# Pacing of the record scatters in the gpsimd queue of the sort phase

A Trainium2 kernel in raw Bass, reviewed for correctness before it was run.

## The reference

~~~python
import numpy as np
import jax
import jax.numpy as jnp
def _softmax(x, axis=-1):
    return jax.nn.softmax(x, axis=axis)
def _gelu(x):
    return jax.nn.gelu(x, approximate=True)
def _silu(x):
    return jax.nn.silu(x)
def _sigmoid(x):
    return jax.nn.sigmoid(x)
def _layernorm(x, axis=-1, eps=1e-05):
    m = jnp.mean(x, axis=axis, keepdims=True)
    v = jnp.var(x, axis=axis, keepdims=True)
    return (x - m) / jnp.sqrt(v + eps)
def _scatter_add(tgt, idx, src, axis=0):
    return tgt.at[idx].add(src)
def _segment_sum(src, seg, n):
    return jax.ops.segment_sum(src, seg, n)
kernel_name = 'mk_gnn_resnorm_d2_gnn_r8_443f5c'
def setup_inputs(seed: int=0):
    np.random.seed(seed)
    _w = jnp.asarray
    def _rec_inputs():
        import jax
        import jax.numpy as jnp
        _gk = jax.random.key(seed)
        x = -0.000202 + 1 * jax.random.normal(jax.random.fold_in(_gk, 1), (12500, 128), jnp.float32)
        src = jax.random.randint(jax.random.fold_in(_gk, 2), (200000,), 0, 12500, jnp.int32)
        dst = jax.random.randint(jax.random.fold_in(_gk, 3), (200000,), 0, 12500, jnp.int32)
        _o = jnp.argsort(dst, stable=True)
        src = src[_o]
        dst = dst[_o]
        edge_attr_16 = 0.000254156 + 0.999948 * jax.random.normal(jax.random.fold_in(_gk, 11), (200000, 16), jnp.float32)
        edge_type_9 = jax.random.randint(jax.random.fold_in(_gk, 13), (200000,), 0, 9, jnp.int32)
        return (x, src, dst, edge_attr_16, edge_type_9)
    x, src, dst, edge_attr_16, edge_type_9 = _rec_inputs()
    def _L0_gnn_setup():
        import jax, jax.numpy as jnp
        import numpy as np
        NUM_EDGE_TYPES = 8
        HIDDEN = 128
        N_NODES = 6250
        N_EDGES = 75000
        def _gru_cell(x, h, W_ih, W_hh, b_ih, b_hh):
            H = h.shape[-1]
            gi = x @ W_ih.T + b_ih
            gh = h @ W_hh.T + b_hh
            i_r, i_z, i_n = (gi[:, :H], gi[:, H:2 * H], gi[:, 2 * H:])
            h_r, h_z, h_n = (gh[:, :H], gh[:, H:2 * H], gh[:, 2 * H:])
            r = jax.nn.sigmoid(i_r + h_r)
            z = jax.nn.sigmoid(i_z + h_z)
            n = jnp.tanh(i_n + r * h_n)
            return (1.0 - z) * n + z * h
        key = jax.random.key(seed)
        ks = jax.random.split(key, 10)
        H = HIDDEN
        h = jax.random.normal(ks[0], (N_NODES, H), dtype=jnp.float32)
        edge_index = jax.random.randint(ks[1], (2, N_EDGES), 0, N_NODES, dtype=jnp.int32)
        edge_type = jax.random.randint(ks[2], (N_EDGES,), 0, NUM_EDGE_TYPES + 1, dtype=jnp.int32)
        s = 1.0 / np.sqrt(H)
        W_msg = jax.random.uniform(ks[3], (H, H), jnp.float32, -s, s)
        b_msg = jax.random.uniform(ks[4], (H,), jnp.float32, -s, s)
        edge_embed = jax.random.normal(ks[5], (NUM_EDGE_TYPES + 1, H), dtype=jnp.float32)
        W_ih = jax.random.uniform(ks[6], (3 * H, H), jnp.float32, -s, s)
        W_hh = jax.random.uniform(ks[7], (3 * H, H), jnp.float32, -s, s)
        b_ih = jax.random.uniform(ks[8], (3 * H,), jnp.float32, -s, s)
        b_hh = jax.random.uniform(ks[9], (3 * H,), jnp.float32, -s, s)
        return {'h': h, 'edge_index': edge_index, 'edge_type': edge_type, 'num_nodes': N_NODES, 'W_msg': W_msg, 'b_msg': b_msg, 'edge_embed': edge_embed, 'W_ih': W_ih, 'W_hh': W_hh, 'b_ih': b_ih, 'b_hh': b_hh}
    _L0_gnn_all = _L0_gnn_setup()
    _L0_gnn_in = {k: v for k, v in _L0_gnn_all.items() if k in ('W_msg', 'b_msg', 'edge_embed', 'W_ih', 'W_hh', 'b_ih', 'b_hh')}
    del _L0_gnn_all
    def _L1_gnn_setup():
        import jax, jax.numpy as jnp
        import numpy as np
        N, E, H, DE = (6250, 100000, 128, 16)
        BN_EPS = 1e-05
        def _bn_eval(h, g, b, rm, rv):
            return g * (h - rm) * jax.lax.rsqrt(rv + BN_EPS) + b
        def _gin_layer(x, ei, ea, p, concat):
            enc_w, enc_b, w1, b1, g, be, rm, rv, w2, b2 = p
            ee = ea @ enc_w + enc_b
            src = x[ei[1]]
            h = jnp.concatenate([src, ee], axis=1) if concat else src + ee
            agg = jax.ops.segment_sum(h, ei[0], num_segments=x.shape[0])
            h = agg @ w1 + b1
            h = jax.nn.relu(_bn_eval(h, g, be, rm, rv))
            return h @ w2 + b2
        key = jax.random.key(seed)
        ks = jax.random.split(key, 32)
        d = {'x': jax.random.normal(ks[0], (N, H), jnp.float32), 'edge_index': jax.random.randint(ks[1], (2, E), 0, N, jnp.int64 if jax.config.jax_enable_x64 else jnp.int32), 'edge_attr': jax.random.normal(ks[2], (E, DE), jnp.float32), 'self_loop_index': 0, 'self_loop_type': 1, 'enc_w0': jax.random.normal(ks[3], (DE, H), jnp.float32) * 0.1, 'enc_b0': jax.random.normal(ks[4], (H,), jnp.float32) * 0.1, 'w1_0': jax.random.normal(ks[5], (H, 2 * H), jnp.float32) * 0.05, 'b1_0': jax.random.normal(ks[6], (2 * H,), jnp.float32) * 0.05, 'g0': jax.random.normal(ks[7], (2 * H,), jnp.float32), 'be0': jax.random.normal(ks[8], (2 * H,), jnp.float32) * 0.1, 'rm0': jax.random.normal(ks[9], (2 * H,), jnp.float32) * 0.1, 'rv0': jax.random.uniform(ks[10], (2 * H,), jnp.float32, 0.5, 1.5), 'w2_0': jax.random.normal(ks[11], (2 * H, H), jnp.float32) * 0.05, 'b2_0': jax.random.normal(ks[12], (H,), jnp.float32) * 0.05, 'enc_w': jax.random.normal(ks[13], (2, DE, H), jnp.float32) * 0.1, 'enc_b': jax.random.normal(ks[14], (2, H), jnp.float32) * 0.1, 'w1': jax.random.normal(ks[15], (2, 2 * H, 2 * H), jnp.float32) * 0.05, 'b1': jax.random.normal(ks[16], (2, 2 * H), jnp.float32) * 0.05, 'g': jax.random.normal(ks[17], (2, 2 * H), jnp.float32), 'be': jax.random.normal(ks[18], (2, 2 * H), jnp.float32) * 0.1, 'rm': jax.random.normal(ks[19], (2, 2 * H), jnp.float32) * 0.1, 'rv': jax.random.uniform(ks[20], (2, 2 * H), jnp.float32, 0.5, 1.5), 'w2': jax.random.normal(ks[21], (2, 2 * H, H), jnp.float32) * 0.05, 'b2': jax.random.normal(ks[22], (2, H), jnp.float32) * 0.05}
        return d
    _L1_gnn_all = _L1_gnn_setup()
    _L1_gnn_in = {k: v for k, v in _L1_gnn_all.items() if k in ('enc_w0', 'enc_b0', 'w1_0', 'b1_0', 'g0', 'be0', 'rm0', 'rv0', 'w2_0', 'b2_0', 'enc_w', 'enc_b', 'w1', 'b1', 'g', 'be', 'rm', 'rv', 'w2', 'b2')}
    del _L1_gnn_all
    return {'x': x, 'src': src, 'dst': dst, 'edge_attr_16': edge_attr_16, 'edge_type_9': edge_type_9, 'L0_gnn_W_msg': _L0_gnn_in['W_msg'], 'L0_gnn_b_msg': _L0_gnn_in['b_msg'], 'L0_gnn_edge_embed': _L0_gnn_in['edge_embed'], 'L0_gnn_W_ih': _L0_gnn_in['W_ih'], 'L0_gnn_W_hh': _L0_gnn_in['W_hh'], 'L0_gnn_b_ih': _L0_gnn_in['b_ih'], 'L0_gnn_b_hh': _L0_gnn_in['b_hh'], 'L1_gnn_enc_w0': _L1_gnn_in['enc_w0'], 'L1_gnn_enc_b0': _L1_gnn_in['enc_b0'], 'L1_gnn_w1_0': _L1_gnn_in['w1_0'], 'L1_gnn_b1_0': _L1_gnn_in['b1_0'], 'L1_gnn_g0': _L1_gnn_in['g0'], 'L1_gnn_be0': _L1_gnn_in['be0'], 'L1_gnn_rm0': _L1_gnn_in['rm0'], 'L1_gnn_rv0': _L1_gnn_in['rv0'], 'L1_gnn_w2_0': _L1_gnn_in['w2_0'], 'L1_gnn_b2_0': _L1_gnn_in['b2_0'], 'L1_gnn_enc_w': _L1_gnn_in['enc_w'], 'L1_gnn_enc_b': _L1_gnn_in['enc_b'], 'L1_gnn_w1': _L1_gnn_in['w1'], 'L1_gnn_b1': _L1_gnn_in['b1'], 'L1_gnn_g': _L1_gnn_in['g'], 'L1_gnn_be': _L1_gnn_in['be'], 'L1_gnn_rm': _L1_gnn_in['rm'], 'L1_gnn_rv': _L1_gnn_in['rv'], 'L1_gnn_w2': _L1_gnn_in['w2'], 'L1_gnn_b2': _L1_gnn_in['b2']}
def reference(x, src, dst, edge_attr_16, edge_type_9, L0_gnn_W_msg, L0_gnn_b_msg, L0_gnn_edge_embed, L0_gnn_W_ih, L0_gnn_W_hh, L0_gnn_b_ih, L0_gnn_b_hh, L1_gnn_enc_w0, L1_gnn_enc_b0, L1_gnn_w1_0, L1_gnn_b1_0, L1_gnn_g0, L1_gnn_be0, L1_gnn_rm0, L1_gnn_rv0, L1_gnn_w2_0, L1_gnn_b2_0, L1_gnn_enc_w, L1_gnn_enc_b, L1_gnn_w1, L1_gnn_b1, L1_gnn_g, L1_gnn_be, L1_gnn_rm, L1_gnn_rv, L1_gnn_w2, L1_gnn_b2):
    import jax
    import jax.numpy as jnp
    def _L0_gnn_ref(h, edge_index, edge_type, num_nodes, W_msg, b_msg, edge_embed, W_ih, W_hh, b_ih, b_hh):
        import jax, jax.numpy as jnp
        import numpy as np
        NUM_EDGE_TYPES = 8
        HIDDEN = 128
        N_NODES = 6250
        N_EDGES = 75000
        def _gru_cell(x, h, W_ih, W_hh, b_ih, b_hh):
            H = h.shape[-1]
            gi = x @ W_ih.T + b_ih
            gh = h @ W_hh.T + b_hh
            i_r, i_z, i_n = (gi[:, :H], gi[:, H:2 * H], gi[:, 2 * H:])
            h_r, h_z, h_n = (gh[:, :H], gh[:, H:2 * H], gh[:, 2 * H:])
            r = jax.nn.sigmoid(i_r + h_r)
            z = jax.nn.sigmoid(i_z + h_z)
            n = jnp.tanh(i_n + r * h_n)
            return (1.0 - z) * n + z * h
        src = edge_index[0]
        dst = edge_index[1]
        src_h = h[src] @ W_msg.T + b_msg
        emb = edge_embed[jnp.clip(edge_type, 0, NUM_EDGE_TYPES)]
        msg = src_h + emb
        messages = jax.ops.segment_sum(msg, dst, num_segments=num_nodes)
        h_new = _gru_cell(messages, h[:num_nodes], W_ih, W_hh, b_ih, b_hh)
        result = jnp.zeros_like(h).at[:num_nodes].set(h_new)
        return result
    def _L1_gnn_ref(x, edge_index, edge_attr, self_loop_index, self_loop_type, enc_w0, enc_b0, w1_0, b1_0, g0, be0, rm0, rv0, w2_0, b2_0, enc_w, enc_b, w1, b1, g, be, rm, rv, w2, b2):
        import jax, jax.numpy as jnp
        import numpy as np
        N, E, H, DE = (6250, 100000, 128, 16)
        BN_EPS = 1e-05
        def _bn_eval(h, g, b, rm, rv):
            return g * (h - rm) * jax.lax.rsqrt(rv + BN_EPS) + b
        def _gin_layer(x, ei, ea, p, concat):
            enc_w, enc_b, w1, b1, g, be, rm, rv, w2, b2 = p
            ee = ea @ enc_w + enc_b
            src = x[ei[1]]
            h = jnp.concatenate([src, ee], axis=1) if concat else src + ee
            agg = jax.ops.segment_sum(h, ei[0], num_segments=x.shape[0])
            h = agg @ w1 + b1
            h = jax.nn.relu(_bn_eval(h, g, be, rm, rv))
            return h @ w2 + b2
        n = x.shape[0]
        loops = jnp.arange(n, dtype=edge_index.dtype)
        ei = jnp.concatenate([edge_index, jnp.stack([loops, loops])], axis=1)
        sl_attr = jnp.zeros((n, edge_attr.shape[1]), edge_attr.dtype)
        sl_attr = sl_attr.at[:, self_loop_index].set(jnp.asarray(self_loop_type, edge_attr.dtype))
        ea = jnp.concatenate([edge_attr, sl_attr], axis=0)
        p0 = (enc_w0, enc_b0, w1_0, b1_0, g0, be0, rm0, rv0, w2_0, b2_0)
        h = jax.nn.relu(_gin_layer(x, ei, ea, p0, concat=False))
        for i in range(2):
            pi = tuple((a[i] for a in (enc_w, enc_b, w1, b1, g, be, rm, rv, w2, b2)))
            h = _gin_layer(h, ei, ea, pi, concat=True)
            if i < 1:
                h = jax.nn.relu(h)
        return h
    edge_index = jnp.stack([src, dst])
    x = _layernorm(x + _L0_gnn_ref(x, edge_index, edge_type_9, 12500, L0_gnn_W_msg, L0_gnn_b_msg, L0_gnn_edge_embed, L0_gnn_W_ih, L0_gnn_W_hh, L0_gnn_b_ih, L0_gnn_b_hh), axis=-1)
    x = _layernorm(x + _L1_gnn_ref(x, edge_index, edge_attr_16, 0, 1, L1_gnn_enc_w0, L1_gnn_enc_b0, L1_gnn_w1_0, L1_gnn_b1_0, L1_gnn_g0, L1_gnn_be0, L1_gnn_rm0, L1_gnn_rv0, L1_gnn_w2_0, L1_gnn_b2_0, L1_gnn_enc_w, L1_gnn_enc_b, L1_gnn_w1, L1_gnn_b1, L1_gnn_g, L1_gnn_be, L1_gnn_rm, L1_gnn_rv, L1_gnn_w2, L1_gnn_b2), axis=-1)
    return x
_drawn_inputs = setup_inputs
def setup_inputs(seed=0):
    import zlib
    import numpy as np
    out = dict(_drawn_inputs(seed))
    spreads = {}
    factors = {'L0_gnn_W_msg': 3.723,
     'L0_gnn_W_hh': 7.959,
     'L0_gnn_b_ih': 7.31,
     'L0_gnn_b_hh': 33.428,
     'L1_gnn_enc_w0': 3.347,
     'L1_gnn_b1_0': 6.456,
     'L1_gnn_be0': 3.437,
     'L1_gnn_rm0': 3.897,
     'L1_gnn_b2_0': 3.073,
     'L1_gnn_b1': 8.0,
     'L1_gnn_be': 8.0,
     'L1_gnn_rm': 7.074,
     'L1_gnn_b2': 8.0}
    for name, (base, spread) in spreads.items():
        noise = np.random.default_rng([zlib.crc32(name.encode()), seed]).standard_normal(out[name].shape)
        drawn = base * np.exp(spread * noise) if base else spread * noise
        out[name] = jnp.asarray(drawn.astype(out[name].dtype))
    for name, factor in factors.items():
        out[name] = (out[name] * factor).astype(out[name].dtype)
    return out
~~~

## The kernel before

This version passed the check below.

Parts that the change does not touch are left out, as marked.

~~~python
import concourse.bass as bass
from concourse import mybir
from concourse.alu_op_type import AluOpType as ALU
from contextlib import ExitStack
F32 = mybir.dt.float32
BF16 = mybir.dt.bfloat16
F16 = mybir.dt.float16
F32R = mybir.dt.float32r
U16 = mybir.dt.uint16
U8 = mybir.dt.uint8
I32 = mybir.dt.int32
ACT = mybir.ActivationFunctionType
X = mybir.AxisListType.X
P = 128
N = 12500
NB = 98
NP = NB * P
NX = NP + P
E = 200000
C = 1563
RW = 20
SKEW = 41
EPS = 1e-5
PADS = 0
GT = 4
GB = 7
NGR = NB // GB
J = 15
ND = NB * J
JX = J
XD = 4 * JX
QS0 = 16 * JX - 2
K = 7
TS = [(K + 1) // 2, K // 2]
TO = [0, TS[0]]
LT = TS[0]
LR = 6
NS = NB * K
TRASH = ND + NS
CP = 1564
NTQ = TRASH + CP
SG = 25
BD = 4 * J
HALF = 2 * J
MR = 5
RM = 6
AH = 4
HB = [0, 16, 32, BD - 4, BD]
NQ0 = (C + GT - 1) // GT
QL = 2 * NB
LEAD = 4
ROW_AT = [13 * i // 8 for i in range(8)]
XC = 3 * P + 51
QR = 16
TC = 56
XW = 400
OFF_ROW = 8
IX = 49
DR = 4
NT = C + NB
NTP = 1664
NTF = 1624
W0 = 64
NBIN = NB + 1
W5 = 5
NG5 = 313
CH = 8
CW = CH * W5
NCH = (NG5 + CH - 1) // CH
RC = 64
NRC = NTP // RC
NK = (NP + 511) // 512
# ... lines 73 to 97 left out
WIN = windows()
NG = WIN[-1].g0 + WIN[-1].groups
HEAD = WIN[1].hi
CUTS = {0: [16, 36], 1: [36]}
class Piece:
    def __init__(self, w, a, b, n):
        self.w, self.a, self.b, self.n = w, a, b, n
        self.first, self.end = w.lo + a if w.dense else WIN[w.q - 1].end, min(w.lo + b, w.end)
def pieces():
    got = []
# ... lines 108 to 113 left out
PIECES = pieces()
def ranked_beside(x, tile):
    w = x.w if x.b < x.w.n else WIN[x.w.q + 1]
    return x.w.g0 + x.b // GT + (tile - x.first) // GT * w.groups // 16 - 1
NULLS_FIRST = 4
LAG = 3
PACE = 54
CLAG = 4
HU = 13
# ... lines 123 to 130 left out
CARRY = carries()
class Unit:
    def __init__(self, j, u, c0):
# ... lines 134 to 138 left out
        self.at = 4 * (u % HU)
        self.first = j % 2 == 0
        self.turn = None
def units():
# ... lines 143 to 151 left out
UNITS = units()
TURNED = [x for x in UNITS if x.turn is not None]
CELLS = [(m, i) for m, x in enumerate(UNITS) for i in range(x.n)]
# ... lines 155 to 160 left out
NEA = (JX + 1) // 2 * 6
CUT_U = [0, 5, 9, HU, 17, 21, SG]
# ... lines 163 to 173 left out
BATCH = [Batch(6 * p + i, p, a, b) for p in range((JX + 1) // 2) for i, (a, b) in enumerate(zip(CUT_U, CUT_U[1:]))]
# ... lines 175 to 195 left out
UNIT_AT, UNIT_REST = beside()
XAT = {6 + 2 * i: i for i in range(SG)}
def loaded(k):
    return 16 * sum(min(2, JX - 2 * (e // 2)) for e in range(k % 2, k + 1, 2))
def unit_turned(s):
    return 16 * (s // 2 + 1)
def scattered(q):
    return 16 * sum(WIN[i].end - (WIN[i - 1].end if i else 0) for i in range(q % 3, q + 1, 3))
def node_groups():
# ... lines 205 to 215 left out
NGRP, NODE = [], []
# ... lines 217 to 219 left out
PLACE = {4 * x.u + i: x.n0 + i for x in NGRP for i in range(x.nb)}
# ... lines 221 to 235 left out
SLOTS = first_schedule()
INDEX_AT = [range(NS // IX * k // len(SLOTS), NS // IX * (k + 1) // len(SLOTS)) for k in range(len(SLOTS))]
COUNTED = {s[0]: i for i, s in enumerate(SLOTS) if s[1]}
GATHERED = {s[0]: i for i, s in enumerate(SLOTS) if s[1] is False}
# ... lines 240 to 249 left out
ORDER = list(range(J, SG)) + list(range(J))
# ... lines 251 to 260 left out
GRP = [Group(k) for k in range(3 * SG)]
# ... lines 262 to 265 left out
ENC = 7
FIRST = Steps({15: 0, 27: 1, 37: 2}, 4, 5, (9, 10), 15, 20, 21, 22, 23, 10, 13)
LATER = Steps({9: 0, 21: 1, 31: 2}, 0, None, (6, 7), 12, 17, 18, 19, 20, 9, 12)
# ... lines 269 to 274 left out
WIDE = [0]
# ... lines 276 to 333 left out
def general(nc, ctx, kept, used, gathers, x, dst, src, typ, ea, wmsgT, wihT, whhT, emb, bmsg, bih, bhh, encT, w1a, w1b, w2, pv, out):
    WM, WI, WH, EC, W1A, W1B, W2, MM, EB, PV, SCL, IOTA, DIF, TRI, IDN, ONE, V17, EP, ZER, FL, FW = kept.tensors
    PS = kept.banks
    spare = [Later(s) for s in used]
    def sb(name, shape, dt=F32):
        return ctx.enter_context(nc.sbuf_tensor(name, shape, dt))
    def new(name):
        return Later(gathers.pop())
    def sem(name):
        return spare.pop() if spare else Later(Sem(ctx.enter_context(nc.semaphore(name))))
    RBd = nc.dram_tensor("rec_b", (P * NTP, 3), F32).ap()
    RAd = nc.dram_tensor("rec_a", (P * NTP, RW), F32).ap()
    X1d = nc.dram_tensor("x1_rows", (NP, P), F32).ap()
    H1d = nc.dram_tensor("h1_rows", (NP, P), F32).ap()
    H2d = nc.dram_tensor("h2_rows", (NP, P), F32).ap()
    BIG = sb("BIG", [P, 2 * NX])
    XR = sb("XR", [P, 6800])
    DR = sb("DR", [P, 8192])
    SRCi = sb("SRCi", [P, C], I32)[:, :]
    BT = BIG[64:97, NX + 9600:NX + 9600 + NTP].bitcast(I32)
    G = sb("G", [P, 4, GT, P])
    S_ = sb("S", [P, 4, GT, P])
    BR = BIG[64:65, NX + 8000:NX + 9536].rearrange("p (a n) -> p a n", a=3)
    IDB = sb("IDB", [P, P], BF16)
    ONB = sb("ONB", [P, 1], BF16)
    CNT = sb("CNT", [P, 2, NBIN])
    BASE = sb("BASE", [P, 2, NBIN])
    SM = sb("SM", [P, 4, 100])
    SMI = sb("SMI", [P, 2, 100], I32)
    SC = sb("SC", [P, 4, 4])
    SCI = sb("SCI", [P, 2, 4], I32)
    TEND = sb("TEND", [1, 2, NB])
    tables_ready = []
    AGG = BIG[:, 0:NX]
# ... lines 368 to 378 left out
    TYPF = dq(1564)
    dq(144)
    HI = dq(788).bitcast(BF16)
    TMPI = DR[:, 4060:4060 + C].bitcast(I32)
    JUNK = [DR[:, 4060 + 788 * i:4060 + 788 * (i + 1)].bitcast(BF16) for i in range(2)]
    GE = DR[:, 4060:4060 + NTP // 2].bitcast(BF16)
    IOTT = DR[:, 6368:6368 + NTP]
    dw = carve(DR[:, 4060:])
    OH = [dw(248).bitcast(BF16)[:, 0:W5 * NBIN].rearrange("p (c b) -> p c b", b=NBIN) for _ in range(4)]
    PRD = [dw(W5 * NBIN).rearrange("p (c b) -> p c b", b=NBIN) for _ in range(2)]
    RNK = [dw(CW) for _ in range(2)]
    RKI = [dw(3 * CW).bitcast(I32).rearrange("p (a c) -> p a c", a=3) for _ in range(2)]
    hi_ = carve(BIG[:, NX:2 * NX])
    RECB = hi_(3 * C).rearrange("p (c w) -> p c w", w=3)
    POSB = hi_(C).bitcast(I32)
    xr = carve(XR)
    POSA = xr(C).bitcast(I32)
    DSTi = xr(C).bitcast(I32)
    RELS = xr(782).bitcast(BF16)
    EAR = [xr(CW * 16).rearrange("p (c w) -> p c w", w=16) for _ in range(2)]
    RECA = [xr(CW * RW).rearrange("p (c w) -> p c w", w=RW) for _ in range(2)]
    NULA = XR[:, 3908:3908 + 52 * RW].rearrange("p (c w) -> p c w", w=RW)
    NULB = XR[:, 5188:5188 + 416 * 3].rearrange("p (c w) -> p c w", w=3)
# ... lines 402 to 404 left out
    RAR = [xr2(RC * RW).rearrange("p (c w) -> p c w", w=RW) for _ in range(3)]
    IDXA = xr2(NTP).bitcast(I32)
    RELA = xr2(NTP // 2).bitcast(BF16)
# ... lines 408 to 410 left out
    OT = [dr0(GT * 9).rearrange("p (c w) -> p c w", w=9) for _ in range(4)]
    dr = carve(DR)
    XB = [dr(P) for _ in range(4)]
    XMT = [dr(2 * P) for _ in range(2)]
    RZ = [dr(2 * P) for _ in range(2)]
    TN = [dr(P) for _ in range(2)]
    DD = [dr(2 * P) for _ in range(2)]
    ST = [dr(GB * 8).rearrange("p (c w) -> p c w", w=8) for _ in range(2)]
    dy = carve(DR[:, 6368:])
    Y = [dy(GB * P).rearrange("p (c w) -> p c w", w=P) for _ in range(2)]
    dr2 = carve(DR)
    HID = [dr2(1024).rearrange("p (c w) -> p c w", w=512) for _ in range(2)]
    TRS = [dr2(512).rearrange("p (c w) -> p c w", w=P) for _ in range(2)]
    XO = [dr2(512).rearrange("p (c w) -> p c w", w=P) for _ in range(2)]
    ST2 = [dr2(32).rearrange("p (c w) -> p c w", w=8) for _ in range(2)]
    OUTS = [dr2(512) for _ in range(2)]
# ... lines 427 to 488 left out
    SETUP_ZER, SETUP_NULB, SETUP_NULA, SETUP_C = 4, 6, 8, 11
# ... lines 490 to 498 left out
    def sort_vector(v, S, st):
# ... lines 500 to 555 left out
        R = PS[4][:, 0:W5 * NBIN].rearrange("p (c b) -> p c b", b=NBIN)
# ... lines 557 to 589 left out
    def sort_tensor(t, S):
# ... lines 591 to 606 left out
        R = PS[4][:, 0:W5 * NBIN].rearrange("p (c b) -> p c b", b=NBIN)
# ... lines 608 to 708 left out
    def part1_vector(v):
        st = Count(step1)
        q0_set()
        A = aggs[0]
# ... lines 713 to 851 left out
    def part2_vector(v):
        st = Count(step2)
        for lay in range(3):
            layer_set(lay)
            A = aggs[1 + lay]
# ... lines 857 to 963 left out
    def part2_scalar(s):
        for lay in range(3):
            layer_set(lay)
            A = aggs[1 + lay]
# ... lines 968 to 1002 left out
    def part1_tensor(t):
        q0_set()
        A = aggs[0]
# ... lines 1006 to 1063 left out
    def part2_tensor(t):
        for lay in range(3):
            layer_set(lay)
            A = aggs[1 + lay]
# ... lines 1068 to 1097 left out
    def part1_gpsimd(g):
        q0_set()
        A = aggs[0]
# ... lines 1101 to 1149 left out
    def part1_sync(y):
        q0_set()
        A = aggs[0]
# ... lines 1153 to 1188 left out
    def part2_sync(y):
        for lay in range(3):
            layer_set(lay)
            A = aggs[1 + lay]
# ... lines 1193 to 1253 left out
def program(nc, x, dst, src, typ, ea, wmsgT, wihT, whhT, emb, bmsg, bih, bhh, encT, w1a, w1b, w2, pv, out):
    ctx = ExitStack()
    with ctx:
        def sb(name, shape, dt=F32, into=ctx):
            return into.enter_context(nc.sbuf_tensor(name, shape, dt))
        made_sems = []
        def sem(name):
            made_sems.append(Sem(ctx.enter_context(nc.semaphore(name))))
            return made_sems[-1]
        RAd = nc.dram_tensor("rec_q", (P * NTQ, RW), F32).ap()
        Md = nc.dram_tensor("counts", (SG * P, J * 1024), BF16).ap()
        HDd = [nc.dram_tensor(f"h{i}_dense", (P * BD, 2 * P), F32).ap() for i in range(3)]
        HGd = [nc.dram_tensor(f"h{i}_gathered", (NP - P * BD, 3 * P), BF16).ap() for i in range(3)]
        HTd = [nc.dram_tensor(f"h{i}_cols", (P, NP), F32).ap() for i in range(3)]
        XPd = nc.dram_tensor("x_parts", (NX, 3 * P), BF16).ap()
        X1d = nc.dram_tensor("x1_q", (NP, P), F32).ap()
        ADd = nc.dram_tensor("x_sums", (P, 512 * JX), F32).ap()
        TPd = nc.dram_tensor("attr_parts", (34, NP), F32).ap()
# ... lines 1272 to 1276 left out
        WM = sb("WM", [P, P])
        WI = sb("WI", [P, 384])
        WH = sb("WH", [P, 384])
        EC = sb("EC", [P, 51])
# ... lines 1281 to 1283 left out
        MMA = sb("MM", [P, 3, 256])
        MM = MMA[0:17, :, :]
        EB = sb("EB", [96, 2, P])
        PV = sb("PV", [P, 33])
        SCL = sb("SCL", [P, 3, 4])
        IOTA = sb("IOTA", [P, P])
        DIF = sb("DIF", [P, P])
        TRI = sb("TRI", [P, P])
        IDN = sb("IDN", [P, P])
        ONE = sb("ONE", [P, P])
        V17 = sb("V17", [17, 4])
        EP = sb("EP", [P, 1])
        ZER = sb("ZER", [P, 1])
        FL = sb("FL", [1, 8], I32)
        FW = sb("FW", [P, 8])
        NCNT = sb("NCNT", [P, NB])
        IOTH = sb("IOTH", [P, P], F16)
        PS = [ctx.enter_context(nc.psum_tensor(f"ps{i}", [P, 512], F32)) for i in range(8)]
        quick = ExitStack()
        IDXA = sb("IDXA", [P, NS], I32, quick)
        RELA = sb("RELA", [P, NS], F32, quick)
        ECT = sb("ECT", [17, P], F32, quick)
        MMR = sb("MMR", [98, 2, 256], F32R, quick)
        ACS = sb("ACS", [P, NB, 17], F32, quick)
# ... lines 1308 to 1311 left out
        DREL = sb("DREL", [P, C], F32, front)
        TYPF = sb("TYPF", [P, C], F16, front)
        WMI = sb("WMI", [P, 384], F32, front)
        EBI = sb("EBI", [16, 512], F32, front)
        PADX = sb("PADX", [P, 3 * P], BF16, front)
        EBT = sb("EBT", [P, 16], F32, front)
        WMT = sb("WMT", [P, P], F32, front)
        IO256 = sb("IO256", [P, 256], F16, front)
        XMT = sb("XMT", [P, 2, 2 * P], F32, front)
        RZ = sb("RZ", [P, 2, 2 * P], F32, front)
        DD = sb("DD", [P, 2, 2 * P], F32, front)
        Y = sb("Y", [P, 2, 4, P], F32, front)
        PCW = sb("PC", [P, 2, 1024], F32, front)
        PC = PCW[:, :, 0:768].bitcast(BF16).rearrange("p q (b a f) -> p q b a f", b=4, a=3)
        PCR = PCW[:, :, :].bitcast(F32R).rearrange("p q (b a f) -> p q b a f", b=4, a=2)
        TY0 = sb("TY0", [P, 4, 9], F32, front)
        TAS = PCW[:, :, 768:836].rearrange("p q (c k) -> p q c k", k=17)
        RT = sb("RT", [P, 4, P], F32, front)
        XT = sb("XT", [P, 2, 512], F32, front)
        MT = sb("MT", [P, 3, 1024], BF16, front)
        MTB = sb("MTB", [P, 2, 2048], BF16, front)
        XPS = sb("XPS", [P, 3, 4, 3, P], BF16, front)
        IOTM = sb("IOTM", [P, 7, NB // 7 + 2], F16, front)
        I258 = sb("I258", [P, 3, 88], F16, front)
        BRR = Y[0:1, 0, :, :].rearrange("p a b -> p (a b)")
        front.close()
        recx0 = XPS[:, :, :, :, :].rearrange("p q b a f -> p (q b a f)").bitcast(F32)
        RECX = [recx0[:, IX * RW * i:IX * RW * (i + 1)].rearrange("p (c w) -> p c w", w=RW) for i in range(2)]
        ECR = XMT[:, :, :].rearrange("p a b -> p (a b)")[:, 0:196].rearrange("p (i n) -> p i n", i=2)
        BRI = DD[0:1, :, :].rearrange("p a b -> p (a b)")[:, 0:512]
        BRH = RZ[0:1, :, :].rearrange("p a b -> p (a b)")[:, 0:512]
# ... lines 1343 to 1352 left out
        DJ = big(CP // 2).bitcast(F16)
        RELS = big(CP // 2).bitcast(F16)
        POSF = big(CP)
        POSI = big(C).bitcast(I32)
        MK = [big(80) for _ in range(2)]
        KEY = [big(80) for _ in range(2)]
        RNK = [big(80) for _ in range(2)]
        TW = [big(80) for _ in range(3)]
        RI = [big(80).bitcast(I32) for _ in range(3)]
        OH = [big(GT * NB // 2).bitcast(F16).rearrange("p (c b) -> p c b", b=NB) for _ in range(3)]
        PRD = [big(GT * NB).rearrange("p (c b) -> p c b", b=NB) for _ in range(2)]
        EAR = [big(64 * 16).rearrange("p (c w) -> p c w", w=16) for _ in range(2)]
        RECA = [big(64 * RW).rearrange("p (c w) -> p c w", w=RW) for _ in range(3)]
        recs0 = big(2 * 2 * 4 * HU * RW)
        RECS = [recs0[:, 8 * HU * RW * i:8 * HU * RW * (i + 1)].rearrange("p (j c w) -> p j c w", j=2, w=RW) for i in range(2)]
        DSI = [big(8 * HU).bitcast(I32).rearrange("p (j c) -> p j c", j=2) for _ in range(2)]
        DSK = [big(8 * HU).rearrange("p (j c) -> p j c", j=2) for _ in range(2)]
        DSW = [big(8 * HU).rearrange("p (j c) -> p j c", j=2) for _ in range(2)]
        EAS = [big(2 * 20 * 51 // 2).bitcast(BF16).rearrange("p (j c a k) -> p j c a k", j=2, a=3, k=17) for _ in range(2)]
        OHS = [big(GT * 66).bitcast(BF16).rearrange("p (c b) -> p c b", b=132) for _ in range(3)]
        OHD = [big(129).bitcast(BF16) for _ in range(8)]
        MST = [mst0[:, 512 * i:512 * (i + 1)].bitcast(BF16).rearrange("p (k c) -> p k c", c=P) for i in range(4)]
        CAR = big(NB).bitcast(F16).rearrange("p (a b) -> p a b", a=2)
        SELH = big(64).bitcast(F16)
        I132 = big(69).bitcast(F16).rearrange("p (a b) -> p a b", a=3)
        TRIH = big(64).bitcast(F16)
        ONEH = big(64).bitcast(F16)
        TMPI = recs0[:, 0:C].bitcast(I32)
        TYPi = recs0[:, 1960:1960 + C].bitcast(I32)
        N0B = mst0[:, 0:1600]
        NULA = mst0[:, 1600:1600 + 49 * RW].rearrange("p (c w) -> p c w", w=RW)
        ring = carve(BIG2)
        XG = ring(QR * GT * XW // 2).bitcast(BF16).rearrange("p (q i w) -> p q i w", q=QR, i=GT)
        SX = ring(QR * GT * 128).bitcast(BF16).rearrange("p (q i w) -> p q i w", q=QR, i=GT)
        SXD = ring(DR * GT * 128).bitcast(BF16).rearrange("p (q i w) -> p q i w", q=DR, i=GT)
        OTD = ring(DR * GT * 8).bitcast(BF16).rearrange("p (q i w) -> p q i w", q=DR, i=GT)
        ADB = ring(1024).rearrange("p (a c) -> p a c", a=2)
        SUMR = ring(288).rearrange("p (a c) -> p a c", a=2)
        T10 = ring(256)[0:16, :].rearrange("p (a c) -> p a c", a=2)
        ST = ring(64).rearrange("p (a b c) -> p a b c", a=2, b=4)
        XB = ring(512).rearrange("p (a c) -> p a c", a=4)
        layers = ExitStack()
        HP = sb("HP", [P, BD, 2, P], F32R, layers)
        MS = sb("MS", [P, MR, 1024], BF16, layers)
        MSR = sb("MSR", [P, RM, 2, 512], F32R, layers)
        GL = sb("GL", [P, LR, LT, 448], BF16, layers)
        SL = sb("SL", [P, LR, LT, P], BF16, layers)
        HTI = sb("HTI", [P, 2, 512], F32, layers)
        AGS = sb("AGS", [P, 512], F32, layers)
        HID = sb("HID", [P, 2, 512], F32, layers)
        HTO = sb("HTO", [P, 2, 512], F32, layers)
        T17 = sb("T17", [17, 2, 512], F32, layers)
        TP = sb("TP", [17, 2, 2, 512], F32R, layers)
        TL = sb("TL", [98, 2, 512], F32R, layers)
        PLW = sb("PCL", [P, 2, 1024], F32, layers)
        PCL = PLW[:, :, 0:768].bitcast(BF16).rearrange("p q (b a f) -> p q b a f", b=4, a=3)
        PLR = PLW[:, :, :].bitcast(F32R).rearrange("p q (b a f) -> p q b a f", b=4, a=2)
        RL = sb("RL", [P, 4, P], F32, layers)
        STL = sb("STL", [P, 2, 4, 8], F32, layers)
        REA = sb("REA", [P, 4 * K * (2 * RW + 51)], F32, layers)
        RECL = REA[:, 0:8 * K * RW].rearrange("p (a c w) -> p a c w", a=2, w=RW)
        EAP = REA[:, 8 * K * RW:4 * K * (2 * RW + 51)].bitcast(BF16).rearrange("p (a c r k) -> p a c r k", a=2, r=3, k=17)
        ER = sb("ER", [P, 4 * K, 17], F32, layers)
        CNT = sb("CNTQ", [17, SG + 1], F32, layers)
        ROW = MMA[:, :, :].rearrange("p a b -> p (a b)")[:, 0:2 * (P + 17)].rearrange("p (a b) -> p a b", a=2)
        MSB = MS[:, :, :].bitcast(U8)
        layers.close()
        XO = REA[:, 0:1024].rearrange("p (a c f) -> p a c f", a=2, c=4)
        YL = REA[:, 1024:2048].rearrange("p (a c f) -> p a c f", a=2, c=4)
# ... lines 1422 to 1436 left out
        rec_made = sem("rec_made")
        scat = [sem(f"scattered{i}") for i in range(3)]
        recs_in = [sem(f"recs_in{i}") for i in range(2)]
        ohs = sem("cell_src")
# ... lines 1441 to 1527 left out
        CONST_NULA, CONST_ALL = 3, 13
# ... lines 1529 to 1602 left out
        def window_places(v, x):
# ... lines 1604 to 1631 left out
            v.wait_ge(dve.sem, dve.total)
            v.tensor_copy(POSI[:, x.first:x.end], POSF[:, x.first:x.end]).then_inc(*placed.inc())
        def rank_onehot(v, w, i):
            g = w.g0 + i
# ... lines 1636 to 1659 left out
        def cells_vector(v, m):
# ... lines 1661 to 1666 left out
            for b in batches_at(m, 3):
                cell_attrs_low(v, b)
            if x.at == 0 and x.first:
                v.wait_ge(recs_in[k % 2].sem, loaded(k))
                if k >= 2:
# ... lines 1672 to 1861 left out
        def first_vector(v):
            for i in range(4):
                v.wait_ge(m_out[i].sem, 16 * len(range(i, SG * J, 4)))
            for i in range(3):
                v.wait_ge(scat[i].sem, scattered(24 - (24 - i) % 3))
            for i in range(2):
                v.memset(SUMR[:, i, P + 9:P + 10], 1.0).then_inc(*dve.inc())
# ... lines 1869 to 2046 left out
        def records_scalar(s, w):
# ... lines 2048 to 2053 left out
            if q >= 3:
                s.wait_ge(scat[q % 3].sem, scattered(q - 3))
            s.copy(RECA[q % 3][:, 0:n, 2:18], EAR[q % 2][:, 0:n, :]).then_inc(*rec_made.inc())
            s.copy(RECA[q % 3][:, 0:n, 0].bitcast(I32), DSTi[:, a:w.end]).then_inc(*rec_made.inc())
# ... lines 2058 to 2066 left out
        def cells_scalar(s, m):
# ... lines 2068 to 2075 left out
            for i in range(x.n // 2):
# ... lines 2077 to 2081 left out
                s.copy(MTB[:, m % 2, 1024 * i:1024 * (i + 1)], MT[:, m % 3, 512 * i:512 * (i + 1)].bitcast(U8)).then_inc(*mtb.inc())
            if x.u == 0 and x.first and x.pair:
                for j in range(x.j - 2, x.j):
                    sums_scalar(s, j)
# ... lines 2086 to 2307 left out
        def cells_tensor(t, m):
# ... lines 2309 to 2313 left out
            t.wait_ge(ea3.sem, b.n + 1)
            if x.first and n >= 2:
                t.wait_ge(att_out.sem, n - 1)
            for i in range(x.n):
                c = x.c0 + i
                got = t.matmul(PS[4 + n % 2][:, 51 * i:51 * (i + 1)], OHS[m % 3][:, i, 0:P],
                               EAS[b.n % 2][:, x.j % 2, 4 * (x.u - b.u0) + i, :, :].rearrange("p a k -> p (a k)"),
                               start=x.first and i == 0, stop=last and i == x.n - 1, skip_group_check=True)
                if i == x.n - 1:
                    got.then_inc(*att.inc())
# ... lines 2324 to 2469 left out
                if lb:
                    f = before - SG
                    t.wait_ge(tp_in[f % 2].sem, 32 * (f // 2 + 1))
                if before:
                    t.wait_ge(hid_act.sem, 2 * before)
                t.wait_ge(agg_done.sem, before + 1)
                for i in range(2):
                    cols = slice(P * i, P * (i + 1))
                    got = t.matmul(PS[4 + i][:, 0:wb], W1A[:, lb, cols], AGS[:, 0:wb], start=True, stop=lb == 0)
                    if lb:
                        got = t.matmul(PS[4 + i][:, 0:wb], MMR[:, lb - 1, cols], TL[:, before % 2, 0:wb], start=False, stop=True)
                    got.then_inc(*hid_mm.inc())
            if step == 1:
                t.wait_ge(hid_act.sem, 2 * before + 2)
                if before:
                    free_rows(t, before - 1)
                if before == SG + 3:
                    t.wait_ge(flags.sem, 3)
                t.matmul(PS[6][:, 0:wb], W2[:, lb, 0, :], HID[:, 0, 0:wb], start=True, stop=False)
                t.matmul(PS[6][:, 0:wb], W2[:, lb, 1, :], HID[:, 1, 0:wb], start=False, stop=True).then_inc(*out_mm.inc())
            if step == 2:
                t.wait_ge(out_act.sem, before + 1)
                for i in range(nb):
                    got = t.transpose(PS[6][:, P * i:P * (i + 1)], HTO[:, before % 2, P * i:P * (i + 1)], IDN[:])
                got.then_inc(*tr_mm.inc())
        def encoded_tensor(t, before):
            t.wait_ge(t17_done.sem, 2 * before + 1)
            t.matmul(PS[before % 2][:, 0:GRP[before].w], ECT[:], T17[:, before % 2, 0:GRP[before].w], start=False, stop=True,
                     skip_group_check=True).then_inc(*enc_mm.inc())
        def rows_tensor(t, x, g):
            r, c, at = x.group0 + g, g // 2, g % 2
            n, w = x.block0 + c, XC if x.lay == 0 else 3 * P
            bank = PS[3 + 4 * (n % 2)]
            t.wait_ge(rows_in[r % LR].sem, layer_rows(r))
            t.wait_ge(row_hot.sem, r + 1)
            if x.lay == 0:
                t.wait_ge(row_attr.sem, r + 1)
            if at == 0 and n >= 2:
                t.wait_ge(row_red.sem, n - 1)
            for i in range(TS[at]):
                got = t.matmul(bank[:, 0:w], SL[:, r % LR, i, :], GL[:, r % LR, i, 0:w], start=at + i == 0,
                               stop=at == 1 and i == TS[1] - 1, skip_group_check=True)
            got.then_inc(*row_sum.inc())
        def widened(e, g):
            if on_vector(g):
                e.wait_ge(wide_dve.sem, WIDE[g + 1])
            else:
                e.wait_ge(mtb.sem, len(CELLS) // 2 + g + 1 - WIDE[g + 1])
        def layer_tensor(t, k):
            if k == 3 * SG:
                for step in range(3):
                    mlp_tensor(t, step, k - 1)
                return
            x = GRP[k]
            lay, w = x.lay, x.w
            bank = PS[k % 2]
            first = 1 <= k <= SG
            mlp_at = steps_of(k).mlp
            if k >= 2:
                t.wait_ge(agg_done.sem, k - 1)
            for d in range(BD):
                g = HALF * k + d // 2
                if d % 2 == 0:
                    widened(t, g)
                if k % SG == 0 and d in HB:
                    t.wait_ge(hp_in[HB.index(d)].sem, 16 * (lay + 1))
                for part in range(2):
                    got = t.matmul(bank[:, 0:w], HP[:, d, part, :], MSR[:, g % RM, d % 2, 0:w], start=d + part == 0,
                                   stop=lay > 0 and d + part == BD, skip_group_check=True)
                if d % 2:
                    got.then_inc(*m_used.inc())
                for i in range(x.groups):
                    if d == 4 * ROW_AT[i] + 3:
                        rows_tensor(t, x, i)
                if first and d == ENC:
                    encoded_tensor(t, k - 1)
                if k and d in mlp_at:
                    mlp_tensor(t, mlp_at[d], k - 1)
                for c in range(x.nb):
                    if d == turn_at(c):
                        turn_tensor(t, x, c)
            if k == SG + 3:
                t.wait_ge(flags.sem, 2)
                free_rows(t, k - 1)
                t.matmul(PS[6][0:1, 0:1], CNT[:, SG:SG + 1], V17[:, 1:2], start=True, stop=True).then_inc(*flags_pe.inc())
                t.matmul(PS[6][0:1, 1:2], FW[:, 4:5], ONE[:, 0:1], start=True, stop=True).then_inc(*flags_pe.inc())
        def quick_tensor(t):
            sort_tensor(t)
            weights_tensor(t)
            first_tensor(t)
            for k in range(3 * SG + 1):
                layer_tensor(t, k)
            t.wait_ge(tr_mm.sem, 3 * SG)
            t.sem_inc(*done.inc())
        def quick_gpsimd(g):
            g.iota(IOTA[:], [[1, P]], base=0, channel_multiplier=0, allow_small_or_imprecise_dtypes=True).then_inc(*iotas.inc())
            g.iota(DIF[:], [[1, P]], base=0, channel_multiplier=-1, allow_small_or_imprecise_dtypes=True).then_inc(*iotas.inc())
            g.iota(I258[:, :, 0:86], [[86, 3], [1, 86]], base=0, channel_multiplier=0, allow_small_or_imprecise_dtypes=True).then_inc(*iotas.inc())
            g.iota(POSF, [[1, CP]], base=TRASH, channel_multiplier=NTQ, allow_small_or_imprecise_dtypes=True).then_inc(*iotas.inc())
            g.iota(N0B, [[P, 100], [0, 16]], base=-P, channel_multiplier=0, allow_small_or_imprecise_dtypes=True).then_inc(*iotas.inc())
            g.iota(IO256[:], [[1, 256]], base=0, channel_multiplier=0, allow_small_or_imprecise_dtypes=True).then_inc(*iotas.inc())
            g.iota(I132[:, :, 0:44], [[44, 3], [1, 44]], base=0, channel_multiplier=0, allow_small_or_imprecise_dtypes=True).then_inc(*iotas.inc())
            g.wait_ge(nulls.sem, 16 * NULLS_FIRST)
            for x in PIECES:
                q, a = x.w.q, WIN[x.w.q - 1].end if x.w.q else 0
                if q == NULLS_FIRST // 2 and x.first == a:
                    g.wait_ge(nulls_rest.sem, 16 * (TRASH // 49 - NULLS_FIRST))
                g.wait_ge(placed.sem, x.n + 1)
                g.wait_ge(rec_made.sem, 3 + 3 * (q + 1))
                for c in range(x.first, x.end):
                    if q < 24 and (c - x.first) % GT == 0 and ranked_beside(x, c) > x.w.g0 + x.b // GT:
                        g.wait_ge(prod.sem, ranked_beside(x, c))
                    g.indirect_dma_start(
                        out=RAd, out_offset=bass.IndirectOffsetOnAxis(ap=POSI[:, c:c + 1], axis=0),
                        in_=RECA[q % 3][:, c - a, :], in_offset=None).then_inc(*scat[q % 3].inc(16))
            for i in range(4):
                g.wait_ge(m_out[i].sem, 16 * len(range(i, SG * J, 4)))
            for i in range(3):
                g.wait_ge(scat[i].sem, scattered(24 - (24 - i) % 3))
            g.wait_ge(weights_dve.sem, 4)
            for i in range(2):
                g.wait_ge(xp_out[i].sem, stored(SG - 1 - i) + 16 * (i == 0))
            for q in range(QS0, NQ0):
                r = q - QS0
                if summed_beside(r) > 0:
                    g.wait_ge(q0_sum.sem, summed_beside(r))
                for i in range(tiles_of(q, C)):
                    g.indirect_dma_start(
                        out=XG[:, r % QR, i, 0:3 * P], out_offset=None, in_=XPd,
                        in_offset=bass.IndirectOffsetOnAxis(ap=SRCi[:, GT * q + i:GT * q + i + 1], axis=0)).then_inc(*rows_in[r % QR].inc(16))
            g.wait_ge(idx_made.sem, 2 * (NS // IX))
            for i in range(2):
                g.wait_ge(x1_out[i].sem, stored(SG - 1 - i))
                g.wait_ge(pc_out[i].sem, stored(SG - 1 - i))
                g.wait_ge(xt_out[i].sem, stored(SG - 1 - i))
            for lay in range(3):
                if lay:
                    for i in range(2):
                        g.wait_ge(hb_out[i].sem, gathered_stored(lay, i))
                for x in GRP[SG * lay:SG * (lay + 1)]:
                    for r in range(x.group0, x.group0 + x.groups):
                        a = K * (4 * x.u + (r - x.group0) // 2) + TO[r % 2]
                        if r >= LR:
                            g.wait_ge(row_sum.sem, r - LR + 1)
                        for i in range(TS[r % 2]):
                            g.indirect_dma_start(
                                out=GL[:, r % LR, i, 0:3 * P], out_offset=None, in_=HGd[lay],
                                in_offset=bass.IndirectOffsetOnAxis(ap=IDXA[:, a + i:a + i + 1], axis=0)).then_inc(*rows_in[r % LR].inc(16))
            g.wait_ge(row_sum.sem, 3 * QL)
            g.sem_inc(*done.inc())
        def attrs_sync(y, w):
            q, a = w.q, WIN[w.q - 1].end if w.q else 0
            if q >= 2:
                y.wait_ge(rec_made.sem, 3 + 3 * (q - 1))
            y.dma_start(EAR[q % 2][:, 0:w.end - a, :], ea_v[:, a:w.end, :]).then_inc(*ea_in[q % 2].inc(16))
        def cell_records_sync(y, k):
            first = k // 2 * 2
            if k % 2 == 0:
                for q in range(max(0, first - 1), first + 3):
                    y.wait_ge(scat[q % 3].sem, scattered(q))
            if k >= 2:
                y.wait_ge(ohs.sem, last_unit(lambda z: z.half == k - 2) + 1)
            at, w = (0, 4 * HU) if k % 2 == 0 else (4 * HU, NB - 4 * HU)
            for j in range(first, min(first + 2, JX)):
                y.dma_start(RECS[k % 2][:, j % 2, 0:w, :], RAv[:, NB * j + at:NB * j + at + w, :]).then_inc(*recs_in[k % 2].inc(16))
        def blocks_sync(y, k):
            if k == 0:
                for i in range(2):
                    y.wait_ge(xp_out[i].sem, stored(SG - 1 - i))
            if k >= 3:
                y.wait_ge(xd.sem, cells_to(last_unit(lambda z: z.load == k - 3)))
            u = k % SG
            n = min(4, NB - 4 * u)
            y.dma_start(XPS[:, k % 3, 0:n, :, :].rearrange("p b a f -> p b (a f)"),
                        XPd[512 * u:512 * u + P * n, :].rearrange("(b p) f -> p b f", p=P)).then_inc(*xps_in[k % 3].inc(16))
        def sums_out_sync(y, j):
            y.wait_ge(acc_out.sem, j + 1)
            y.dma_start(ADd[:, 512 * j:512 * (j + 1)], XT[:, j % 2, :]).then_inc(*ad_out[j % 2].inc(16))
        def cells_sync(y, m):
            x = UNITS[m]
            if m == 0:
                y.wait_ge(flags.sem, 1)
                cell_records_sync(y, 0)
                for i in range(2):
                    blocks_sync(y, i)
            if x.first:
                if x.u == 4:
                    cell_records_sync(y, 2 * x.pair + 1)
                if x.u == 18 and 2 * x.pair + 2 < JX:
                    cell_records_sync(y, 2 * x.pair + 2)
                if x.load + 2 <= UNITS[-1].load:
                    blocks_sync(y, x.load + 2)
                if x.u == 1 and x.pair:
                    for j in range(x.j - 2, x.j):
                        sums_out_sync(y, j)
            if x.turn is None:
                return
            s = x.turn
            y.wait_ge(mt_out.sem, pairs_to(m))
            if s >= 4:
                y.wait_ge(m_out[s % 4].sem, 16 * (s // 4))
            y.dma_start(MST[s % 4][:, 0:2 * x.n, :], MT[:, m % 3, 0:256 * x.n], transpose=True).then_inc(*turn_out[s % 2].inc(16))
            if s:
                counts_out_sync(y, s - 1)
        def counts_out_sync(y, s):
            x = TURNED[s]
            y.wait_ge(turn_out[s % 2].sem, unit_turned(s))
            y.dma_start(Mv[x.u, :, x.j, 0:256 * x.n], MST[s % 4][:, 0:2 * x.n, :].rearrange("p k c -> p (k c)")).then_inc(*m_out[s % 4].inc(16))
        def x_in_sync(y, i):
            if i >= 2:
                y.wait_ge(rest1.sem, i - 1)
            n = 4 if i < SG - 1 else 2
            y.dma_start(Y[:, i % 2, 0:n, :], x[512 * i:512 * i + P * n, :].rearrange("(b p) f -> p b f", p=P)).then_inc(*xl_in[i % 2].inc(16))
        def x_out_sync(y, i):
            y.wait_ge(part3.sem, i + 1)
            n = 4 if i < SG - 1 else 2
            y.dma_start(XPd[512 * i:512 * i + P * n, :].rearrange("(b p) f -> p b f", p=P),
                        PC[:, i % 2, 0:n, :, :].rearrange("p b a f -> p b (a f)")).then_inc(*xp_out[i % 2].inc(16))
        def sort_sync(y):
            y.dma_start(SRCi[:, 0:HEAD], src[:, 0:HEAD]).then_inc(*idx_head.inc(16))
            y.dma_start(DSTi[:, 0:HEAD], dst[:, 0:HEAD]).then_inc(*idx_head.inc(16))
# ... lines 2691 to 2762 left out
        def first_sync(y):
# ... lines 2764 to 2766 left out
            for i in range(3):
                y.wait_ge(scat[i].sem, scattered(24 - (24 - i) % 3))
            for i in range(4):
                y.wait_ge(m_out[i].sem, 16 * len(range(i, SG * J, 4)))
# ... lines 2771 to 2907 left out
        kept = Kept((WM, WI, WH, EC, W1A, W1B, W2, MM, EB, PV, SCL, IOTA, DIF, TRI, IDN, ONE, V17, EP, ZER, FL, FW), PS)
        indirect = scat + rows_in
        used = [s for s in made_sems[:-1] if s not in indirect]
        ways = general(nc, ctx, kept, used, indirect, x, dst, src, typ, ea, wmsgT, wihT, whhT, emb, bmsg, bih, bhh, encT, w1a, w1b,
# ... lines 2912 to 2928 left out
_SHAPE = (12500, 128)
# ... lines 2930 to 2962 left out
def kernel(**inputs):
# ... lines 2964 to 2968 left out
    for name, a in _layout({k: np.asarray(a) for k, a in inputs.items()}).items():
        arrays[f"in_{name}"] = a
        args.append(nc.dram_tensor(f"in_{name}", a.shape, mybir.dt.from_np(a.dtype), kind="ExternalInput").ap())
    args.append(nc.dram_tensor("out_0", _SHAPE, F32, kind="ExternalOutput").ap())
# ... lines 2973 to 2976 left out
~~~

## The change

The sort phase scatters each window's records into `RAd` with one indirect DMA per column of 128 edges, all issued from gpsimd. The change keeps this stream from running far ahead of the DMA engines. At the start of each group of `GT` columns, gpsimd waits until all but the newest scatter of the window have completed, then issues the next four. The thresholds come from the window's own `scat[q % 3]` semaphore, offset by what the earlier windows on that semaphore have already added.

~~~diff
--- before.py
+++ after.py
@@ -2576,8 +2576,10 @@
                     g.wait_ge(nulls_rest.sem, 16 * (TRASH // 49 - NULLS_FIRST))
                 g.wait_ge(placed.sem, x.n + 1)
                 g.wait_ge(rec_made.sem, 3 + 3 * (q + 1))
                 for c in range(x.first, x.end):
+                    if c - a >= 2 and (c - x.first) % GT == 0:
+                        g.wait_ge(scat[q % 3].sem, (scattered(q - 3) if q >= 3 else 0) + 16 * (c - a - 1))
                     if q < 24 and (c - x.first) % GT == 0 and ranked_beside(x, c) > x.w.g0 + x.b // GT:
                         g.wait_ge(prod.sem, ranked_beside(x, c))
                     g.indirect_dma_start(
                         out=RAd, out_offset=bass.IndirectOffsetOnAxis(ap=POSI[:, c:c + 1], axis=0),
~~~

## The check

The check is the build for the chip, then a run in the instruction-level simulator with its race detector on. The run must end, and the outputs must be finite and agree with the reference within bounds. The ways it can end:

A. it passes
B. a data race: two accesses to the same memory (SBUF, PSUM or DRAM) that nothing orders, a PSUM bank conflict among them
C. a semaphore race: a wait that different increments can meet, or an increment or clear that is not ordered with a wait and can change what the wait sees
D. deadlock or hang: instructions wait on each other for ever, whether the build finds the cycle, the simulator stops, or the run times out
E. NaN or inf turns up in an output or on the way
F. wrong values: finite, but they differ from the reference by more than the check allows
G. a read of memory that was never written or still holds another tile's data, or an access out of bounds
H. the build refuses the kernel: no space, an operand or instruction that the hardware rules do not allow, or a check of the builder such as low-precision accumulation
I. the chip stops the program with an error

## The review, before the run

The change adds one wait and no write. The data paths stay as they were, and the new risk lies in the semaphore `scat[q % 3]`.

**Count of increments against the wait.** Each scatter does `.then_inc(*scat[q % 3].inc(16))`. `scattered(q - 3)` sums the earlier windows of the same residue, so it is the right base for window q. At column `c`, gpsimd has issued `c - a` scatters of this window, for a total of `scattered(q - 3) + 16 * (c - a)`. The wait asks for 16 less than that. The target is always below what has been issued, so gpsimd never waits for a DMA it has yet to issue. No deadlock follows, and neither `prod` nor `placed` is an input to an issued scatter's completion.

**Base of the window.** Window q's scatters wait for `rec_made >= 3 + 3 * (q + 1)`. The scalar engine writes `RECA[q % 3]` only after `s.wait_ge(scat[q % 3].sem, scattered(q - 3))`. All earlier windows on this semaphore are therefore complete before window q adds anything, and the base is sound.

**What can meet the new wait.** Take the first piece of window 0, with `a = x.first = 0`. At `c = 4`, four scatters have been issued (64 if all land) and the wait is for 48. Scatters 0 to 3 may all be in flight. The value 48 can come from scatters 0, 1 and 2, from 1, 2 and 3, or from partial counts of all four. At `c = 8` the wait is for 112 of 128, with the same ambiguity.

Nothing orders these completions. The Trainium skill, in "DMA: Bandwidth & Descriptors", says that a DMA's 16 engines finish independently. It also says that two DMAs in flight on one semaphore let a wait for the earlier one pass on the later one's increments. The threshold therefore does not identify which scatters have landed.

**How the rest of the kernel treats this.** Every other visible wait on a DMA semaphore asks for all that can have been issued on it by then.
- `nulls` and `nulls_rest` are separate semaphores, so that waiting for the first four does not overlap the rest.
- `turn_out[s % 2]` alternates because `counts_out_sync(y, s - 1)` waits while turn `s` is in flight from the same sync queue. Being in one queue was not treated as an order.
- `rows_in` has one semaphore per ring slot and is waited at the slot's full count.
- The scalar and `cell_records_sync` waits on `scat` are at window ends. The next window of that residue cannot start until the scalar has seen that count.

The new wait is the only visible one with a later DMA of the same semaphore outstanding. A race detector that checks semaphores should object at the first such group, even though no buffer reuse relies on the wait.

**Checked and safe.**
- `RECA[q % 3]` reuse still rests on the whole-window wait in `records_scalar`.
- `POSI` columns are ordered by `placed`.
- `RAd` reads wait for full window counts.
- Shapes, dtypes, PSUM and numerics are untouched.
- For `q < 3` the base is 0, and `c - a >= 2` keeps the threshold positive.
- The added waits read a semaphore gpsimd already increments and need no new resource.

**Least trusted place.** `g.wait_ge(scat[q % 3].sem, (scattered(q - 3) if q >= 3 else 0) + 16 * (c - a - 1))`. It would pass only if the detector took scatters in gpsimd's one queue as completing in order. The kernel's other semaphores suggest that it does not.

Chances: A 12%, B 3%, C 80%, D 2%, E 0.5%, F 0.5%, G 0.5%, H 1%, I 0.5%.

Forecast: C

## The result

The version failed with a semaphore race.

~~~text
SemaphoreRace: Pool (I-72788) waits for semaphore $116 scattered0 >= 48, which can be met by Pool (I-72776) (incremented it to 16), Pool (I-72779) (incremented it to 32), Pool (I-72782) (incremented it to 48) and also by Pool (I-72779) (incremented it to 32), Pool (I-72782) (incremented it to 48), Pool (I-72785) (incremented it to 64): on hardware the wait may pass after either.
~~~

## The repair

A later version passed the same check. Against the failing version:

~~~diff
--- before.py
+++ after.py
@@ -2571,37 +2571,37 @@
             g.iota(I132[:, :, 0:44], [[44, 3], [1, 44]], base=0, channel_multiplier=0, allow_small_or_imprecise_dtypes=True).then_inc(*iotas.inc())
             g.wait_ge(nulls.sem, 16 * NULLS_FIRST)
             for x in PIECES:
                 q, a = x.w.q, WIN[x.w.q - 1].end if x.w.q else 0
                 if q == NULLS_FIRST // 2 and x.first == a:
                     g.wait_ge(nulls_rest.sem, 16 * (TRASH // 49 - NULLS_FIRST))
                 g.wait_ge(placed.sem, x.n + 1)
                 g.wait_ge(rec_made.sem, 3 + 3 * (q + 1))
                 for c in range(x.first, x.end):
-                    if c - a >= 2 and (c - x.first) % GT == 0:
-                        g.wait_ge(scat[q % 3].sem, (scattered(q - 3) if q >= 3 else 0) + 16 * (c - a - 1))
                     if q < 24 and (c - x.first) % GT == 0 and ranked_beside(x, c) > x.w.g0 + x.b // GT:
                         g.wait_ge(prod.sem, ranked_beside(x, c))
                     g.indirect_dma_start(
                         out=RAd, out_offset=bass.IndirectOffsetOnAxis(ap=POSI[:, c:c + 1], axis=0),
                         in_=RECA[q % 3][:, c - a, :], in_offset=None).then_inc(*scat[q % 3].inc(16))
             for i in range(4):
                 g.wait_ge(m_out[i].sem, 16 * len(range(i, SG * J, 4)))
             for i in range(3):
                 g.wait_ge(scat[i].sem, scattered(24 - (24 - i) % 3))
             g.wait_ge(weights_dve.sem, 4)
             for i in range(2):
                 g.wait_ge(xp_out[i].sem, stored(SG - 1 - i) + 16 * (i == 0))
             for q in range(QS0, NQ0):
                 r = q - QS0
                 if summed_beside(r) > 0:
                     g.wait_ge(q0_sum.sem, summed_beside(r))
                 for i in range(tiles_of(q, C)):
+                    if r and i == 1:
+                        g.wait_ge(rows_in[(r - 1) % QR].sem, rows_value(r - 1, QR))
                     g.indirect_dma_start(
                         out=XG[:, r % QR, i, 0:3 * P], out_offset=None, in_=XPd,
                         in_offset=bass.IndirectOffsetOnAxis(ap=SRCi[:, GT * q + i:GT * q + i + 1], axis=0)).then_inc(*rows_in[r % QR].inc(16))
             g.wait_ge(idx_made.sem, 2 * (NS // IX))
             for i in range(2):
                 g.wait_ge(x1_out[i].sem, stored(SG - 1 - i))
                 g.wait_ge(pc_out[i].sem, stored(SG - 1 - i))
                 g.wait_ge(xt_out[i].sem, stored(SG - 1 - i))
             for lay in range(3):
~~~

## Which parts matter

Each of these was run through the same check:

- only the part of the repair at lines 2580 to 2581 (from `if c - a >= 2 and (c - x.first) % GT == 0:`) of the failing version: passed the check
- only the part of the repair at lines 2599 to 2599 (from `g.indirect_dma_start(`) of the failing version: failed with a semaphore race, as before

## Why

The fault is the pair of lines added inside the column loop:

`if c - a >= 2 and (c - x.first) % GT == 0:`
`g.wait_ge(scat[q % 3].sem, (scattered(q - 3) if q >= 3 else 0) + 16 * (c - a - 1))`

At column `c` of window `q`, gpsimd has already issued `c - a` scatters of this window. Each of them does `.then_inc(*scat[q % 3].inc(16))`. When all have landed, the semaphore stands at the window's base plus `16 * (c - a)`. The wait asks for 16 less, so it is meant to say that all but the newest scatter are complete.

The numbers of the message can be counted out. The semaphore is `scattered0`, which is `scat[0]`, and the increments run 16, 32, 48, 64. These are the first four on that semaphore, so they belong to window 0, where `a` and the base are both 0. A threshold of 48 gives `c - a - 1 = 3`, so `c = 4`. The scatters of columns 0 to 3 have been issued, and the guard first lets the wait through here.

Nothing makes those four scatters finish in the order of issue. The value 48 can be reached by columns 0, 1 and 2, which is the message's first set (`I-72776`, `I-72779`, `I-72782`). It can equally be reached by columns 1, 2 and 3, which is the second set (`I-72779`, `I-72782`, `I-72785`). The wait therefore does not say which scatters have completed, and the detector reports that it may pass after either set. The same arithmetic gives the same ambiguity at later groups and in later windows, but the message shows only this one.

The removal of those two lines is what repairs the version. Run alone, that part passed the check. It takes away the only wait named in the message and returns this loop to the form that passed before.

This is a cure rather than a silenced check, because no visible buffer reuse relied on the wait. `RECA[q % 3]` is rewritten only after `s.wait_ge(scat[q % 3].sem, scattered(q - 3))`. The readers of `RAd`, such as `cell_records_sync`, wait for whole-window counts. What is lost is the added pacing of the scatters; the `prod` waits that were there before remain.

The other part of the repair adds, in the gather loop, `if r and i == 1:` and `g.wait_ge(rows_in[(r - 1) % QR].sem, rows_value(r - 1, QR))`. Run alone, it failed with a semaphore race, as before, so it does not cure the fault. It paces a different stream through semaphores that differ from one group to the next. The body of `rows_value` is left out. The full repair passed, so the detector accepts that wait.

If pacing of the scatters were still wanted on the same semaphores, a wait for the base plus `16 * (c - a)` would ask for everything issued so far, and only one set of increments could meet it. That form was not run, and it would drain the queue at every group. Alternating scatters over more semaphores is another possibility, also not run.

The evidence does not settle whether later windows would have been reported as well, since the message names one wait. It also does not show what the pacing did for speed.

## On a chip

The wait could pass on a chip with an older scatter still in flight: the Trainium skill's page "DMA: Bandwidth & Descriptors" says that DMAs in flight on one semaphore can fill each other's counts. In the code shown, no reuse of `RECA` and no read of `RAd` rests on this wait, so only the pacing would be less exact than intended and no wrong value follows. No chip run is shown.

## The review in hindsight

The forecast was right, and so was its cause. The deciding step was to count issued scatters against the threshold at a definite column: "At `c = 4`, four scatters have been issued (64 if all land) and the wait is for 48." From there the review named the two sets, 0 to 2 and 1 to 3, which are the two sets in the tool's message.

The second useful step was to keep two questions apart: whether the wait can be met at all, and whether only one set of increments can meet it. The threshold is always below what has been issued, which closed off deadlock but is exactly what opens the race. The comparison with the other waits supported the view that one gpsimd queue would not count as an order. It was put too widely: `cell_records_sync` waits for `scattered(q)` when scatters of window `q + 3` may already be in flight on the same semaphore. That wait is unambiguous because window `q + 3` starts only after the scalar has seen the count, as the review's own last point in that list says.

The review also closed the base of the window with the scalar's wait on `scattered(q - 3)`, so the ambiguity was confined to scatters within one window. No other flaw shows in the argument.

## What to carry to other kernels

When a change adds a wait on a DMA semaphore, count how many DMAs on that semaphore may be in flight when the wait runs. If the threshold is less than everything issued so far, and the newer DMAs were not held back until a wait had already seen that count, different completions can meet it, and issuing the DMAs from one queue does not order them. Wait for the full issued count, or give each in-flight slot its own semaphore. This holds even for a wait that guards no buffer, since the check rejects the ambiguous wait itself.
